# A change to a kernel

A Trainium2 kernel in Tile for eight cores. Each change is traced through the code before it is run; then its result is given, and at the end why.

## The inputs

From the reference program:

~~~python
kernel_name = 'mk_macaron_d1_jaxref_r8_033e99'
~~~

The reference program's inputs, by name, type and shape, before any split over the cores:

~~~text
L0_attn_x: bfloat16 [4, 1024, 128]
L0_attn_norm1_w: bfloat16 [128]
L0_attn_in_proj_w: bfloat16 [548, 128]
L0_attn_conv_w: bfloat16 [288, 4]
L0_attn_conv_b: bfloat16 [288]
L0_attn_A_log: bfloat16 [4, 16]
L0_attn_dt_bias: bfloat16 [4]
L0_attn_D: bfloat16 [4]
L0_attn_out_proj_w: bfloat16 [128, 256]
L0_attn_norm2_w: bfloat16 [128]
L0_attn_gate_w: bfloat16 [352, 128]
L0_attn_up_w: bfloat16 [352, 128]
L0_attn_down_w: bfloat16 [128, 352]
L0_ffn_sw1: bfloat16 [128, 256]
L0_ffn_sw2: bfloat16 [128, 256]
L0_ffn_sw3: bfloat16 [256, 128]
L0_ffn_ew1: bfloat16 [8, 128, 256]
L0_ffn_ew2: bfloat16 [8, 128, 256]
L0_ffn_ew3: bfloat16 [8, 256, 128]
L0_ffn_rw: bfloat16 [128, 8]
L0_ffn_rb: bfloat16 [8]
~~~

## The kernel

This version passes the check below.

~~~python
import numpy as np
import concourse.bass as bass
import concourse.tile as tile
from concourse import mybir
from contextlib import ExitStack
F32 = mybir.dt.float32
BF16 = mybir.dt.bfloat16
U8 = mybir.dt.uint8
AF = mybir.ActivationFunctionType
ALU = mybir.AluOpType
AX = mybir.AxisListType
GROUPS = [list(range(8))]
PI = float(np.pi)
TH_MAX = 190.0
MAGIC = 12582912.0
NH = 256
def input_shard_spec():
    return {"L0_attn_x": (("core_a", "core_b"), "hbm", None)}
def run(*gens):
    gens = list(gens)
    while gens:
        for g in list(gens):
            try:
                next(g)
            except StopIteration:
                gens.remove(g)
def kernel(tc, ins, outs):
    with ExitStack() as st:
        _body(tc, ins, outs, st)
def _body(tc, ins, outs, st):
    nc = tc.nc
    out = outs[0]
    I = {k.replace("L0_attn_", "").replace("L0_ffn_", ""): v[tuple([slice(None)] * len(v.shape))] for k, v in ins.items()}
    cp = st.enter_context(tc.sbuf_pool(name="const", bufs=1))
    wp = st.enter_context(tc.sbuf_pool(name="wts", bufs=1))
    sp = st.enter_context(tc.sbuf_pool(name="act", bufs=1))
    hp = st.enter_context(tc.sbuf_pool(name="hid", bufs=4))
    pp = st.enter_context(tc.psum_pool(name="ps", bufs=2))
    ve, se, ge, te = nc.vector, nc.scalar, nc.gpsimd, nc.tensor
    PB = {"g": 2, "G": 1, "acc": 1, "h1": 2, "h2": 2}
    def ps(tag, name, shape=(128, 512), dt=F32):
        return pp.tile(list(shape), dt, tag=tag, name=name, bufs=PB[tag])
    def S(name, shape, dt=F32):
        return sp.tile(list(shape), dt, name=name)
    def C(name, shape, dt=F32):
        return cp.tile(list(shape), dt, name=name)
    ET = mybir.EngineType
    st.enter_context(tc.manual_schedule(engines={ET.PE, ET.Activation, ET.DVE, ET.Pool}))
    pid = ve.partition_id()
    prev = ve.snap((pid // 2) * 2)
    pidv = ve.snap(pid)
    se.preload_act_table_set("silu_and_others")
    wrm = C("wrm", (128, 512), BF16)
    ve.memset(wrm[:], 1.0)
    def warm(n, tag):
        wps = ps(tag, "wps")
        for _ in range(n):
            te.matmul(wps[:], lhsT=wrm[:, 0:128], rhs=wrm[:], start=True, stop=True)
    warm(8, "g")
    dma = nc.sync.dma_start
    x_sb = [S(f"x_sb{h}", (128, 2, 128), BF16) for h in range(2)]
    xview = I["x"][0].rearrange("(i p) d -> p i d", p=128)
    for h in range(2):
        dma(out=x_sb[h][:], in_=xview[:, 2 * h:2 * h + 2, :])
    ipw = I["in_proj_w"]
    cw_b = C("cw_b", (96, 3, 4), BF16)
    dma(out=cw_b[:], in_=I["conv_w"].rearrange("(j p) k -> p j k", p=96))
    wx = wp.tile([96, 3, 128], BF16, name="wx")
    dma(out=wx[:], in_=ipw[256:544, :].rearrange("(j p) d -> p j d", p=96))
    prm_b = C("prm_b", (128, 4), BF16)
    dma(out=prm_b[:, 0:1], in_=I["norm1_w"].unsqueeze(1))
    rw_b = C("rw_b", (128, 8), BF16)
    dma(out=rw_b[:], in_=I["rw"])
    rb_b = C("rb_b", (128, 8), BF16)
    dma(out=rb_b[:], in_=I["rb"].partition_broadcast(128))
    w1 = wp.tile([128, 9, 256], BF16, name="w1")
    w2 = wp.tile([128, 9, 256], BF16, name="w2")
    w3 = wp.tile([128, 9, 2, 128], BF16, name="w3")
    dma(out=w1[:, 0, :], in_=I["sw1"])
    dma(out=w2[:, 0, :], in_=I["sw2"])
    dma(out=w3[:, 0], in_=I["sw3"].rearrange("(j p) d -> p j d", p=128))
    def load_experts(a, b):
        dma(out=w1[:, 1 + a:1 + b, :], in_=I["ew1"][a:b].rearrange("e p h -> p e h"))
        dma(out=w2[:, 1 + a:1 + b, :], in_=I["ew2"][a:b].rearrange("e p h -> p e h"))
        dma(out=w3[:, 1 + a:1 + b].rearrange("p e j d -> p (e j) d"),
            in_=I["ew3"][a:b].rearrange("e (j p) d -> p (e j) d", p=128))
    load_experts(0, 2)
    load_experts(2, 5)
    load_experts(5, 8)
    cb = C("cb", (1, 288), BF16)
    dma(out=cb[:], in_=I["conv_b"].unsqueeze(0))
    wz = wp.tile([128, 2, 128], BF16, name="wz")
    dma(out=wz[:], in_=ipw[0:256, :].rearrange("(j p) d -> p j d", p=128))
    wd4 = C("wd4", (4, 129), BF16)
    dma(out=wd4[:, 0:128], in_=ipw[544:548, :])
    dma(out=wd4[:, 128:129], in_=I["dt_bias"].unsqueeze(1))
    al64 = C("al64", (64, 1), BF16)
    dma(out=al64[:], in_=I["A_log"].rearrange("h (n o) -> (h n) o", o=1))
    D_b = C("D_b", (128, 4), BF16)
    dma(out=D_b[:], in_=I["D"].partition_broadcast(128))
    dma(out=prm_b[:, 1:2], in_=I["norm2_w"].unsqueeze(1))
    gun = wp.tile([88, 2, 4, 128], BF16, name="gun")
    for q, nm in enumerate(("gate_w", "up_w")):
        dma(out=gun[:, q], in_=I[nm].rearrange("(j p) d -> p j d", p=88))
    dnn = wp.tile([128, 352], BF16, name="dnn")
    dma(out=dnn[:], in_=I["down_w"])
    won = wp.tile([128, 256], BF16, name="won")
    dma(out=won[:], in_=I["out_proj_w"])
    W = type("W", (), {})()
    ones = C("ones", (128, 128))
    ge.memset(ones[:], 1.0)
    mhalf = C("mhalf", (128, 8))
    ge.memset(mhalf[:], -0.5)
    phalf = C("phalf", (128, 8))
    ge.memset(phalf[:], 0.5)
    idf = C("idf", (128, 128))
    ge.affine_select(out=idf[:], in_=ones[:], compare_op=ALU.is_equal, fill=0.0, base=0,
                     pattern=[[-1, 128]], channel_multiplier=1)
    idb = C("idb", (128, 128), BF16)
    rwf = C("rwf", (128, 8))
    rbf = C("rbf", (128, 8))
    def consts_a():
        W.hm = C("hm", (128, 4))
        ge.affine_select(out=W.hm[:], in_=ones[:, 0:4], compare_op=ALU.is_ge, fill=0.0, base=0,
                         pattern=[[-32, 4]], channel_multiplier=1)
        ge.affine_select(out=W.hm[:], in_=W.hm[:], compare_op=ALU.is_ge, fill=0.0, base=31,
                         pattern=[[32, 4]], channel_multiplier=-1)
        W.imr = C("imr", (128, 4))
        ge.affine_select(out=W.imr[:], in_=W.hm[:], compare_op=ALU.is_ge, fill=0.0, base=-16,
                         pattern=[[-32, 4]], channel_multiplier=1)
    def consts_b():
        W.cmu = C("cmu", (128, 4, 4, 32), U8)
        zz = C("zz", (128, 64))
        ge.memset(zz[:], 0.0)
        zv = zz[:].rearrange("p (h n) -> p h n", h=4)
        W.Pm = C("Pm", (128, 4, 2, 16))
        ge.affine_select(out=W.Pm[:, :, 0, :], in_=zv, compare_op=ALU.not_equal, fill=1.0, base=-16,
                         pattern=[[-32, 4], [-1, 16]], channel_multiplier=1)
        ge.affine_select(out=W.Pm[:, :, 1, :], in_=zv, compare_op=ALU.not_equal, fill=-1.0, base=0,
                         pattern=[[-32, 4], [-1, 16]], channel_multiplier=1)
        W.Pb = C("Pb", (128, 128), BF16)
        W.Bm = C("Bm", (128, 4, 16))
        ge.affine_select(out=W.Bm[:], in_=zv, compare_op=ALU.not_equal, fill=1.0, base=-16,
                         pattern=[[-32, 4], [-1, 16]], channel_multiplier=1)
        ge.affine_select(out=W.Bm[:], in_=W.Bm[:], compare_op=ALU.not_equal, fill=1.0, base=0,
                         pattern=[[-32, 4], [-1, 16]], channel_multiplier=1)
        W.par = C("par", (128, 4, 2))
        ge.affine_select(out=W.par[:], in_=ones[:, 0:8].rearrange("p (a b) -> p a b", b=2), compare_op=ALU.not_equal,
                         fill=0.0, base=0, pattern=[[0, 4], [1, 2]], channel_multiplier=0)
        sel4f = C("sel4f", (4, 128))
        ge.affine_select(out=sel4f[:], in_=ones[0:4, :], compare_op=ALU.is_ge, fill=0.0, base=0,
                         pattern=[[1, 128]], channel_multiplier=-32)
        W.sel4 = C("sel4", (4, 128), BF16)
        ge.affine_select(out=W.sel4[:], in_=sel4f[:], compare_op=ALU.is_ge, fill=0.0, base=31,
                         pattern=[[-1, 128]], channel_multiplier=32)
        W.sel64 = C("sel64", (64, 4, 2, 16), BF16)
        W.one = C("oneN", (128, NH))
        W.LL = S("LL", (128, 513))
        W.X = S("X", (128, 513), BF16)
        W.onb = C("onb", (1, 128), BF16)
        W.sc = [S(f"sc{h}", (128, 2, 4, 4, 32), BF16) for h in range(2)]
        W.Kz = [S(f"Kz{h}", (128, 2, 640), BF16) for h in range(2)]
    def consts_c():
        ge.memset(W.one[:], 1.0)
        ge.memset(W.LL[:, 0:1], 0.0)
        ge.memset(W.onb[:], 1.0)
        ge.tensor_copy(out=W.sel64[:], in_=idf[0:64, 0:64].rearrange("p (h o n) -> p h o n", h=4, o=1).to_broadcast([64, 4, 2, 16]))
    def consts_e():
        cmf = C("cmf", (128, 4, 4, 32), BF16)
        ge.affine_select(out=cmf[:], in_=wrm[:].rearrange("p (b h t) -> p b h t", b=4, h=4), compare_op=ALU.is_ge, fill=0.0,
                         base=0, pattern=[[32, 4], [0, 4], [1, 32]], channel_multiplier=-1)
        ge.tensor_copy(out=W.cmu[:], in_=cmf[:])
        for h in range(2):
            ge.memset(W.Kz[h][:], 0.0)
        ge.memset(W.sc[1][:], 0.0)
    def consts_d():
        ve.tensor_copy(out=W.Pb[:], in_=W.Pm[:].rearrange("p h r n -> p (h r n)"))
        W.im1 = C("im1", (128, 1))
        ve.reduce_sum(out=W.im1[:], in_=W.imr[:], axis=AX.X)
        W.im4 = C("im4", (128, 1))
        ve.tensor_scalar(out=W.im4[:], in0=W.im1[:], scalar1=PI / 4, scalar2=None, op0=ALU.mult)
        ve.tensor_copy(out=W.X[:, 0:1], in_=W.im1[:])
        W.odd = C("odd", (128, 1))
        ve.tensor_copy(out=W.odd[:], in_=W.par[:].rearrange("p a b -> p (a b)")[:, bass.ds(pidv, 1)])
        W.hmo = C("hmo", (128, 4))
        ve.tensor_scalar(out=W.hmo[:], in0=W.hm[:], scalar1=W.odd[:], scalar2=None, op0=ALU.mult)
    def rpow(dst, src, tag, eps, mul=1.0):
        n = src.shape[-1]
        t = S(f"rp{tag}", (128, n))
        ve.tensor_scalar(out=t[:], in0=src, scalar1=mul, scalar2=eps, op0=ALU.mult, op1=ALU.add)
        ge.tensor_tensor(out=dst, in0=t[:], in1=mhalf[:, 0:n], op=ALU.pow)
    def stats(src, tag):
        mv = S(f"mv{tag}", (128, 2, 2))
        bs = S(f"bs{tag}", (128, 2, 6))
        for i in range(2):
            ve.bn_stats(out=bs[:, i, :], in_=src[:, i, :])
        for i in range(2):
            ve.bn_aggr(out=mv[:, i, :], in_=bs[:, i, :])
        return mv
    class Half:
        pass
    def front1(src, tag, acc):
        H = Half()
        H.tag = tag
        H.acc, H.first = acc
        mv = stats(src, tag)
        rs = S(f"rs{tag}", (128, 2))
        rpow(rs[:], mv[:, :, 1], tag, 1e-5)
        yield H
        xn = S(f"xn{tag}", (128, 2, 128))
        pT = ps("g", "pT", (128, NH))
        for i in range(2):
            ve.tensor_scalar(out=xn[:, i, :], in0=src[:, i, :], scalar1=mv[:, i, 0:1],
                             scalar2=rs[:, i:i + 1], op0=ALU.subtract, op1=ALU.mult)
            te.transpose(pT[:, 128 * i:128 * i + 128], xn[:, i, :], idf[:])
        yield
        H.xTb = S(f"xTb{tag}", (128, NH), BF16)
        ve.tensor_copy(out=H.xTb[:], in_=pT[:])
        H.xTf = S(f"xTf{tag}", (128, NH))
        se.copy(out=H.xTf[:], in_=pT[:])
        yield
    def router(H):
        tag = H.tag
        pl = ps("g", "pl", (128, 16))
        for i in range(2):
            te.matmul(pl[:, 8 * i:8 * i + 8], lhsT=H.xTf[:, 128 * i:128 * i + 128], rhs=rwf[:], start=True, stop=True)
        yield
        lg = S(f"lg{tag}", (128, 2, 8))
        ve.tensor_tensor(out=lg[:], in0=pl[:].rearrange("p (i e) -> p i e", e=8),
                         in1=rbf[:].unsqueeze(1).to_broadcast([128, 2, 8]), op=ALU.add)
        m8 = S(f"m8{tag}", (128, 2, 8))
        for i in range(2):
            ve.max(out=m8[:, i, :], in_=lg[:, i, :])
        sm = S(f"sm{tag}", (128, 2, 1))
        ve.tensor_tensor(out=sm[:], in0=m8[:, :, 0:1], in1=m8[:, :, 1:2], op=ALU.add)
        df = S(f"df{tag}", (128, 2, 8))
        ve.scalar_tensor_tensor(out=df[:], in0=sm[:].to_broadcast([128, 2, 8]), scalar=-0.5, in1=lg[:],
                                op0=ALU.mult, op1=ALU.add)
        th = S(f"th{tag}", (128, 2, 8))
        se.activation(out=th[:], in_=df[:], func=AF.Tanh)
        mk = S(f"mk{tag}", (128, 2, 8))
        ve.tensor_tensor(out=mk[:], in0=lg[:], in1=m8[:, :, 1:2].to_broadcast([128, 2, 8]), op=ALU.is_ge)
        yield
        ve.tensor_scalar(out=th[:], in0=th[:], scalar1=0.5, scalar2=0.5, op0=ALU.mult, op1=ALU.add)
        H.gt = S(f"gt{tag}", (128, 2, 8), BF16)
        ve.tensor_tensor(out=H.gt[:], in0=th[:], in1=mk[:], op=ALU.mult)
        yield
    def e_gate(H, e):
        if e == 0:
            H.xg = {0: H.xTb}
            return
        G = ps("G", "G", (128, NH))
        for i in range(2):
            te.matmul(G[:, 128 * i:128 * i + 128], lhsT=H.gt[:, i, e - 1:e].to_broadcast([128, 128]),
                      rhs=idb[:], start=True, stop=True)
        Gs = hp.tile([128, NH], BF16, tag="Gs", name="Gs")
        se.copy(out=Gs[:], in_=G[:])
        xg = hp.tile([128, NH], BF16, tag="xg", name="xg")
        ge.tensor_tensor(out=xg[:], in0=H.xTb[:], in1=Gs[:], op=ALU.mult)
        H.xg[e] = xg
    def e_h1(H, e):
        h1 = ps("h1", "h1", (128, 2, NH))
        for j in range(2):
            te.matmul(h1[:, j, :], lhsT=w1[:, e, 128 * j:128 * j + 128], rhs=H.xTb[:], start=True, stop=True)
        s1 = hp.tile([128, 2, NH], BF16, tag="s1", name="s1")
        se.activation(out=s1[:], in_=h1[:], func=AF.Silu)
        H.s1 = getattr(H, "s1", {})
        H.s1[e] = s1
    def e_h2(H, e):
        h2 = ps("h2", "h2", (128, 2, NH))
        for j in range(2):
            te.matmul(h2[:, j, :], lhsT=w2[:, e, 128 * j:128 * j + 128], rhs=H.xg[e][:], start=True, stop=True)
        hb = hp.tile([128, 2, NH], BF16, tag="hb", name="hb")
        ve.tensor_tensor(out=hb[:], in0=h2[:], in1=H.s1[e][:], op=ALU.mult)
        H.hb = getattr(H, "hb", {})
        H.hb[e] = hb
    def e_out(H, e):
        for j in range(2):
            for i in range(2):
                te.matmul(H.acc[:, i, :], lhsT=H.hb[e][:, j, 128 * i:128 * i + 128], rhs=w3[:, e, j, :],
                          start=(H.first and e == 0 and j == 0 and i == 0), stop=(e == 8 and j == 1), skip_group_check=True)
    def moe_seq(HA, HB):
        return [(HA, 0), (HB, 0)] + [(HA, e) for e in range(1, 9)] + [(HB, e) for e in range(1, 9)]
    def moe_steps(seq, k0):
        n = len(seq)
        for k in range(k0, n + 1):
            for off, fn in ((3, e_gate), (1, e_h1), (0, e_h2), (-1, e_out)):
                if 0 <= k + off < n:
                    fn(*seq[k + off])
            yield k
    def moe_start(HA, HB, fb_, pr):
        seq = moe_seq(HA, HB)
        ra, rb = router(HA), router(HB)
        e_gate(HA, 0)
        e_h1(HA, 0)
        next(ra)
        run(fb_)
        e_gate(HB, 0)
        next(pr, None)
        next(ra)
        e_h1(HB, 0)
        next(rb)
        e_h2(HA, 0)
        run(ra)
        next(rb)
        for k in (2, 3, 4):
            e_gate(*seq[k])
        e_h2(HB, 0)
        e_out(HA, 0)
        run(rb)
        e_h1(*seq[2])
        return seq
    def prep():
        prm = C("prm", (128, 2))
        ge.tensor_copy(out=prm[:, 0:1], in_=prm_b[:, 0:1])
        n1, n2 = prm[:, 0:1], prm[:, 1:2]
        W.WU = wp.tile([128, 4, 288], BF16, name="WU")
        cw = C("cw", (96, 3, 4))
        ge.tensor_copy(out=cw[:], in_=cw_b[:])
        wxs = wp.tile([96, 4, 3, 128], BF16, name="wxs")
        for k in range(4):
            for j in range(3):
                se.mul(out=wxs[:, k, j, :], in_=wx[:, j, :], mul=cw[:, j, k:k + 1])
        yield
        wb = []
        for k in range(4):
            b = ps(("h2", "h2", "g", "g")[k], "wu", (128, 288))
            for j in range(3):
                te.matmul(b[:, 96 * j:96 * j + 96], lhsT=wxs[:, k, j, :], rhs=idb[0:96, 0:96], start=True, stop=True)
            wb.append(b)
            if k == 1:
                yield
                for q in range(2):
                    se.mul(out=W.WU[:, q, :], in_=wb[q][:], mul=n1)
                yield
        yield
        ve.tensor_scalar(out=W.WU[:, 2, :], in0=wb[2][:], scalar1=n1, scalar2=None, op0=ALU.mult)
        yield
        ve.tensor_scalar(out=W.WU[:, 3, :], in0=wb[3][:], scalar1=n1, scalar2=None, op0=ALU.mult)
        yield
        W.WZ = wp.tile([128, 384], BF16, name="WZ")
        b = ps("g", "wzp", (128, 386))
        for j in range(2):
            te.matmul(b[:, 128 * j:128 * j + 128], lhsT=wz[:, j, :], rhs=idb[:], start=True, stop=True)
        te.matmul(b[:, 256:384], lhsT=wd4[:, 0:128], rhs=W.sel4[:], start=True, stop=True)
        te.matmul(b[:, 384:385], lhsT=W.sel4[:], rhs=wd4[:, 128:129], start=True, stop=True)
        te.matmul(b[:, 385:386], lhsT=W.sel64[:].rearrange("p h r n -> p (h r n)"), rhs=al64[:], start=True, stop=True)
        yield
        se.mul(out=W.WZ[:], in_=b[:, 0:384], mul=n1)
        W.rowp = C("rowp", (128, 2))
        ve.tensor_copy(out=W.rowp[:], in_=b[:, 384:386])
        W.nA = C("nA", (128, 1))
        ve.tensor_scalar(out=W.nA[:], in0=W.rowp[:, 1:2], scalar1=-1.0, scalar2=None, op0=ALU.mult)
        W.WG = wp.tile([128, 2, 352], BF16, name="WG")
        W.WD = wp.tile([128, 3, 128], BF16, name="WD")
        W.WO = wp.tile([128, 2, 128], BF16, name="WO")
        W.DI = wp.tile([128, 4, 4, 32], BF16, name="DI")
        ge.tensor_copy(out=prm[:, 1:2], in_=prm_b[:, 1:2])
        yield
        for q in range(2):
            b = ps("g", "wg", (128, 352))
            for j in range(4):
                te.matmul(b[:, 88 * j:88 * j + 88], lhsT=gun[:, q, j, :], rhs=idb[0:88, 0:88], start=True, stop=True)
            yield
            ve.tensor_scalar(out=W.WG[:, q, :], in0=b[:], scalar1=n2, scalar2=None, op0=ALU.mult)
        b = ps("g", "wdo", (128, 640), BF16)
        for j in range(2):
            te.transpose(b[:, 128 * j:128 * j + 128], won[:, 128 * j:128 * j + 128], idb[:])
            te.transpose(b[:, 256 + 128 * j:256 + 128 * j + 128], dnn[:, 128 * j:128 * j + 128], idb[:])
        te.transpose(b[0:96, 512:640], dnn[:, 256:352], idb[:])
        yield
        ve.tensor_copy(out=W.WO[:], in_=b[:, 0:256].rearrange("p (j d) -> p j d", j=2))
        yield
        ve.tensor_copy(out=W.WD[:, 0:2, :], in_=b[:, 256:512].rearrange("p (j d) -> p j d", j=2))
        ve.tensor_copy(out=W.WD[0:96, 2, :], in_=b[0:96, 512:640])
        ge.tensor_tensor(out=W.DI[:], in0=idf[:].rearrange("p (b o t) -> p b o t", b=4, o=1).to_broadcast([128, 4, 4, 32]),
                         in1=D_b[:].rearrange("p (a h o) -> p a h o", a=1, o=1).to_broadcast([128, 4, 4, 32]), op=ALU.mult)
        yield
    accT = ps("acc", "acc1", (128, 2, 2, 128))
    fa, fb_ = front1(x_sb[0], "a0", (accT[:, 0], True)), front1(x_sb[1], "a1", (accT[:, 1], False))
    pr = prep()
    consts_a()
    HA = next(fa)
    HB = next(fb_)
    ve.tensor_copy(out=idb[:], in_=idf[:])
    ve.tensor_copy(out=rwf[:], in_=rw_b[:])
    ve.tensor_copy(out=rbf[:], in_=rb_b[:])
    next(pr)
    next(fa)
    next(fb_)
    next(pr)
    consts_b()
    run(fa)
    consts_c()
    seq1 = moe_start(HA, HB, fb_, pr)
    x1 = [None, None]
    xl = [None, None]
    xrT = S("xrT", (128, 515), BF16)
    M = [Half(), Half()]
    def m1(h, acc):
        x1[h] = S(f"x1_{h}", (128, 2, 128))
        ve.scalar_tensor_tensor(out=x1[h][:], in0=acc[:], scalar=0.5, in1=x_sb[h][:], op0=ALU.mult, op1=ALU.add)
        mv = stats(x1[h], f"b{h}")
        rr = S(f"rr{h}", (128, 2))
        rpow(rr[:], mv[:, :, 1], f"b2{h}", 1e-11, 1.0 + 1e-6)
        yield
        xr = S(f"xr{h}", (128, 2, 128), BF16)
        pT = ps("g", "pTb", (128, NH), BF16)
        for i in range(2):
            ve.tensor_scalar(out=xr[:, i, :], in0=x1[h][:, i, :], scalar1=mv[:, i, 0:1],
                             scalar2=rr[:, i:i + 1], op0=ALU.subtract, op1=ALU.mult)
        yield
        for i in range(2):
            te.transpose(pT[:, 128 * i:128 * i + 128], xr[:, i, :], idb[:])
        yield
        if h == 1:
            M[h].hsend = S("hsend", (128, 4), BF16)
            ve.tensor_copy(out=M[h].hsend[:], in_=pT[:, NH - 4:NH])
        ve.tensor_copy(out=xrT[:, 3 + NH * h:3 + NH * h + NH], in_=pT[:])
        yield
        rl = S(f"rl{h}", (128, 2))
        rpow(rl[:], mv[:, :, 1], f"b1{h}", 1e-5)
        xl[h] = S(f"xl{h}", (128, 2, 128))
        for i in range(2):
            ge.tensor_scalar(out=xl[h][:, i, :], in0=x1[h][:, i, :], scalar1=mv[:, i, 0:1],
                             scalar2=rl[:, i:i + 1], op0=ALU.subtract, op1=ALU.mult)
        yield
    ubc = [S(f"ubc{h}", (128, 2, 288), BF16) for h in range(2)]
    Um = [S(f"Um{h}", (128, 4, 2, 256), BF16) for h in range(2)]
    def p_u(h, i, tag):
        pu = ps(tag, "pu", (128, 288))
        for k in range(4):
            c0 = 128 * (2 * h + i) + k
            te.matmul(pu[:], lhsT=xrT[:, c0:c0 + 128], rhs=W.WU[:, k, :], start=(k == 0), stop=False)
        te.matmul(pu[:], lhsT=W.onb[:], rhs=cb[:], start=False, stop=True)
        return pu
    def m_z(h, tag="h2"):
        m = M[h]
        pz = ps(tag, "pz", (128, 2, NH))
        for j in range(2):
            te.matmul(pz[:, j, :], lhsT=W.WZ[:, 128 * j:128 * j + 128], rhs=xrT[:, 3 + NH * h:3 + NH * h + NH], start=True, stop=True)
        m.sz = S(f"sz{h}", (128, 2, NH), BF16)
        se.activation(out=m.sz[:], in_=pz[:], func=AF.Silu)
    pdt = [None, None]
    ev = [S(f"ev{h}", (128, NH)) for h in range(2)]
    def m_dt(h):
        pdt[h] = ps("g", "pdt", (128, NH))
        te.matmul(pdt[h][:], lhsT=W.WZ[:, 256:384], rhs=xrT[:, 3 + NH * h:3 + NH * h + NH], start=True, stop=True)
        ve.tensor_scalar(out=ev[h][:], in0=pdt[h][:], scalar1=W.rowp[:, 0:1], scalar2=40.0, op0=ALU.add, op1=ALU.min)
    bcx = S("bcx", (128, 4, 32))
    bc1 = S("bc1", (128, 32))
    def um_act(h, i, pu):
        for b in range(4):
            se.activation(out=Um[h][:, b, i], in_=pu[:, 0:256], func=AF.Silu, scale=W.hm[:, b:b + 1])
    def after_a():
        g = m1(0, HA.acc)
        next(g)
        yield
        yield
        next(g)
        yield
        next(g)
        yield
        next(g)
        yield
        pu = p_u(0, 1, "g")
        m_dt(0)
        yield
        run(g)
        se.activation(out=bcx[:, 1, :], in_=pu[:, 256:288], func=AF.Silu)
        se.activation(out=ubc[0][:, 1, :], in_=pu[:], func=AF.Silu)
        yield
        m_z(0)
        yield
    ag = after_a()
    for k in moe_steps(seq1, 2):
        if k == 2:
            consts_d()
        if 2 <= k:
            next(pr, None)
        if k >= 11:
            next(ag, None)
        if k == 15:
            consts_e()
    run(ag)
    run(pr)
    mx = m1(1, HB.acc)
    LL, X = W.LL, W.X
    tht = [S(f"tht{h}", (128, NH)) for h in range(2)]
    l1 = [S(f"l1{h}", (128, NH)) for h in range(2)]
    tau = [S(f"tau{h}", (128, NH)) for h in range(2)]
    ph = [S(f"ph{h}", (128, NH)) for h in range(2)]
    kk = [S(f"kk{h}", (128, NH)) for h in range(2)]
    eQ = [S(f"eQ{h}", (128, NH), BF16) for h in range(2)]
    eK = [S(f"eK{h}", (128, NH), BF16) for h in range(2)]
    dQ = [S(f"dQ{h}", (128, 8, 32)) for h in range(2)]
    dK = [S(f"dK{h}", (128, 8, 32)) for h in range(2)]
    mid = S("mid", (128, 16, 1))
    sA = C("sA", (128, 1))
    if True:
        next(mx)
        warm(8, "G")
        se.preload_act_table_set("natural_log_exp_and_others")
        se.activation(out=sA[:], in_=W.rowp[:, 1:2], func=AF.Exp, scale=0.5)
        def dt_a(h):
            se.activation(out=ev[h][:], in_=ev[h][:], func=AF.Exp)
            se.activation(out=ev[h][:], in_=ev[h][:], func=AF.Ln, bias=1.0)
            ve.scalar_tensor_tensor(out=tht[h][:], in0=pdt[h][:], scalar=W.rowp[:, 0:1], in1=ev[h][:], op0=ALU.add, op1=ALU.max)
            ve.tensor_scalar(out=tht[h][:], in0=tht[h][:], scalar1=sA[:], scalar2=TH_MAX, op0=ALU.mult, op1=ALU.min)
        def dt_b(h):
            se.activation(out=l1[h][:], in_=tht[h][:], func=AF.Square)
            se.activation(out=l1[h][:], in_=l1[h][:], func=AF.Ln, bias=1.0)
            o = NH * h
            ve.tensor_tensor_scan(out=LL[:, 1 + o:1 + o + NH], data0=W.one[:], data1=l1[h][:],
                                  initial=(0.0 if h == 0 else LL[:, o:o + 1]), op0=ALU.mult, op1=ALU.add)
            LLv = LL[:, 1 + o:1 + o + NH].rearrange("p (c t) -> p c t", t=32)
            LLe = LL[:, o:o + NH].rearrange("p (c t) -> p c t", t=32)
            if h == 0:
                yield
            mv_ = LLv[:, :, 15:16].to_broadcast([128, 8, 32])
            ve.tensor_tensor(out=dQ[h][:], in0=LLv, in1=mv_, op=ALU.subtract)
            ge.tensor_tensor(out=dK[h][:], in0=LLe, in1=mv_, op=ALU.subtract)
            ve.tensor_copy(out=mid[:, 8 * h:8 * h + 8], in_=LLv[:, :, 15:16])
            yield
        def dt_c(h):
            se.activation(out=eQ[h][:], in_=dQ[h][:].rearrange("p c t -> p (c t)"), func=AF.Exp, scale=-0.5)
            se.activation(out=eK[h][:], in_=dK[h][:].rearrange("p c t -> p (c t)"), func=AF.Exp, scale=0.5, bias=W.nA[:])
            ge.tensor_tensor(out=eK[h][:], in0=eK[h][:], in1=tht[h][:], op=ALU.mult)
        dt_a(0)
        next(mx)
        next(mx)
        next(mx)
        m_dt(1)
        hall = S("hall", (128, 8, 4), BF16)
        with tc.collective(replica_groups=GROUPS, shared_outs=[hall[:]], sems=1) as cc:
            (recv,) = cc.sems
            inc = cc.remote_dma_broadcast_einops(hall[:], M[1].hsend[:], remote_sem=recv, repeat="R p f -> S p R f")
            cc.wait_inc(recv, inc, acquire=[hall[:]])
        b0 = dt_b(0)
        next(b0)
        pus = {}
        for ti in (2, 3):
            pus[ti] = p_u(1, ti - 2, "h1")
        ve.tensor_scalar(out=xrT[:, 0:3], in0=hall[:].rearrange("p r f -> p (r f)")[:, bass.ds(prev * 4 + 1, 3)],
                         scalar1=W.odd[:], scalar2=None, op0=ALU.mult)
        pus[0] = p_u(0, 0, "h2")
        dt_a(1)
        run(b0)
        dt_c(0)
        ebx = S("ebx", (128, 3, 32))
        slot = {2: 0, 3: 1, 0: 2}
        run(dt_b(1))
        for ti in (2, 3, 0):
            se.activation(out=ebx[:, slot[ti], :], in_=pus[ti][:, 256:288], func=AF.Exp, scale=-1.0)
        se.activation(out=ebx[:], in_=ebx[:], func=AF.Ln, bias=1.0)
        se.activation(out=ebx[:], in_=ebx[:], func=AF.Exp, scale=-1.0)
        dt_c(1)
        for ti in (2, 3, 0):
            ve.tensor_tensor(out=bcx[:, ti, :], in0=pus[ti][:, 256:288], in1=ebx[:, slot[ti], :], op=ALU.mult)
        bcv = bcx[:].rearrange("p i (r n) -> p i r n", r=2)
        sq = S("sq", (128, 4, 2, 16))
        ve.tensor_tensor(out=sq[:], in0=bcv, in1=bcv, op=ALU.mult)
        ss = S("ss", (128, 8))
        ve.tensor_reduce(out=ss[:].rearrange("p (i r) -> p i r", i=4), in_=sq[:], axis=AX.X, op=ALU.add)
        ge.tensor_tensor(out=ss[:], in0=ss[:], in1=phalf[:], op=ALU.pow)
        run(mx)
        da = S("da", (128, 16))
        ve.tensor_tensor(out=da[:, 0:15], in0=mid[:, 1:16, 0], in1=mid[:, 0:15, 0], op=ALU.subtract)
        ve.tensor_tensor(out=da[:, 15:16], in0=LL[:, 512:513], in1=mid[:, 15:16, 0], op=ALU.subtract)
        ea = S("ea", (128, 16))
        em = S("em", (128, 16, 1))
        se.activation(out=em[:], in_=mid[:], func=AF.Exp, scale=-0.5)
        se.activation(out=ea[:], in_=da[:], func=AF.Exp, scale=-0.5)
        se.preload_act_table_set("sigmoid_and_others")
        for h in range(2):
            se.activation(out=ev[h][:], in_=l1[h][:], func=AF.Sigmoid, scale=-0.5)
        abig = [S(f"abig{h}", (128, 64, 8)) for h in range(2)]
        for h in range(2):
            ge.memset(abig[h][:, :, 7:8], 0.0)
            ge.tensor_copy(out=abig[h][:, :, 0:7], in_=ea[:, 8 * h:8 * h + 7].unsqueeze(1).to_broadcast([128, 64, 7]))
        for h in range(2):
            ve.tensor_tensor(out=tau[h][:], in0=tht[h][:], in1=ev[h][:], op=ALU.mult)
            se.activation(out=tau[h][:], in_=tau[h][:], func=AF.Arctan)
        ve.tensor_scalar(out=ss[:], in0=ss[:], scalar1=1e-6, scalar2=None, op0=ALU.add)
        ve.reciprocal(out=ss[:], in_=ss[:])
        bcn = S("bcn", (128, 4, 2, 16), BF16)
        ve.tensor_tensor(out=bcn[:], in0=bcv, in1=ss[:].rearrange("p (i r o) -> p i r o", r=2, o=1).to_broadcast([128, 4, 2, 16]), op=ALU.mult)
        bcr = S("bcr", (128, 2, 4, 8, 16), BF16)
        for r in range(2):
            ve.tensor_copy(out=bcr[:, r], in_=bcn[:, :, r, :].unsqueeze(2).to_broadcast([128, 4, 8, 16]))
        pbc = [None, None]
        for h in range(2):
            pbc[h] = ps("g", "pbc", (128, 2, NH))
            for r in range(2):
                for i in range(2):
                    te.matmul(pbc[h][:, r, 128 * i:128 * i + 128], lhsT=bcr[:, r, 2 * h + i].rearrange("p a b -> p (a b)"), rhs=idb[:], start=True, stop=True)
        se.preload_act_table_set("silu_and_others")
        warm(9, "G")
        for h in range(2):
            ve.tensor_tensor_scan(out=ph[h][:], data0=W.one[:], data1=tau[h][:],
                                  initial=(W.im4[:] if h == 0 else ph[0][:, NH - 1:NH]), op0=ALU.mult, op1=ALU.add)
        for h in range(2):
            ve.tensor_scalar(out=kk[h][:], in0=ph[h][:], scalar1=1.0 / PI, scalar2=MAGIC, op0=ALU.mult, op1=ALU.add)
        for h in range(2):
            ve.tensor_scalar(out=kk[h][:], in0=kk[h][:], scalar1=MAGIC, scalar2=None, op0=ALU.subtract)
        for h in range(2):
            ve.scalar_tensor_tensor(out=kk[h][:], in0=ph[h][:], scalar=1.0 / PI, in1=kk[h][:], op0=ALU.mult, op1=ALU.subtract)
        BT = [S(f"BT{h}", (128, NH), BF16) for h in range(2)]
        for h in range(2):
            ve.tensor_tensor(out=BT[h][:], in0=pbc[h][:, 0], in1=eK[h][:], op=ALU.mult)
        CT = [S(f"CT{h}", (128, NH), BF16) for h in range(2)]
        Qbd = [S(f"Qbd{h}", (128, 4, NH), BF16) for h in range(2)]
        Kd = [S(f"Kd{h}", (128, NH), BF16) for h in range(2)]
        QF = [S(f"QF{h}", (128, 8, 32), BF16) for h in range(2)]
        KT = [S(f"KT{h}", (128, 2, 128), BF16) for h in range(2)]
        Hst = [S(f"Hst{h}", (128, 64, 8), BF16) for h in range(2)]
        tE = [S(f"tE{h}", (128, 64)) for h in range(2)]
        pI, pK = [None, None], [None, None]
        def k_a(h):
            o = NH * h
            se.activation(out=X[:, 1 + o:1 + o + NH], in_=kk[h][:], func=AF.Sin, scale=2.0 * PI * 0.9999998)
            px = ps(("G", "acc")[h], "px", (128, NH))
            te.matmul(px[:], lhsT=W.Pb[:], rhs=X[:, o:o + NH], start=True, stop=True)
            ve.tensor_tensor(out=Kd[h][:], in0=px[:], in1=BT[h][:], op=ALU.mult)
            pK[h] = ps(("h2", "G")[h], "pK", (128, NH), BF16)
            for i in range(2):
                te.transpose(pK[h][:, 128 * i:128 * i + 128], Kd[h][:, 128 * i:128 * i + 128], idb[:])
        def k_b(h):
            se.copy(out=KT[h][:].rearrange("p i r -> p (i r)"), in_=pK[h][:])
        def k_c(h):
            pI[h] = ps(("h2", "acc")[h], "pI", (128, 64, 8))
            for i in range(2):
                for hd in range(4):
                    te.matmul(pI[h][32 * hd:32 * hd + 32, :, 4 * i:4 * i + 4].rearrange("p d c -> p c d"),
                              lhsT=KT[h][:, i, 32 * hd:32 * hd + 32], rhs=Um[h][:, :, i, 64 * hd:64 * hd + 64],
                              start=True, stop=True, skip_group_check=True)
        def k_z(h):
            for i in range(2):
                ge.tensor_copy(out=W.Kz[h][:, i].rearrange("p (b x) -> p b x", x=160)[:, :, 0:32],
                               in_=Kd[h][:, 128 * i:128 * i + 128].rearrange("p (b t) -> p b t", b=4))
        def q_a(h, eng):
            o = NH * h
            eng.tensor_tensor(out=CT[h][:], in0=pbc[h][:, 1], in1=eQ[h][:], op=ALU.mult)
            eng.tensor_tensor(out=CT[h][:], in0=CT[h][:], in1=X[:, 1 + o:1 + o + NH], op=ALU.mult)
        def q_b(h, hds, eng):
            for hd in hds:
                if eng is se:
                    se.mul(out=Qbd[h][:, hd, :], in_=CT[h][:], mul=W.hm[:, hd:hd + 1])
                else:
                    eng.tensor_scalar(out=Qbd[h][:, hd, :], in0=CT[h][:], scalar1=W.hm[:, hd:hd + 1], scalar2=None, op0=ALU.mult)
        def q_f(h):
            ge.tensor_tensor(out=QF[h][:], in0=CT[h][:].rearrange("p (c t) -> p c t", t=32),
                             in1=em[:, 8 * h:8 * h + 8].to_broadcast([128, 8, 32]), op=ALU.mult)
        def scan(h):
            ve.tensor_tensor_scan(out=Hst[h][:].rearrange("p d c -> p (d c)"), data0=pI[h][:].rearrange("p d c -> p (d c)"),
                                  data1=abig[h][:].rearrange("p d c -> p (d c)"), initial=0.0, op0=ALU.add, op1=ALU.mult)
            ve.tensor_tensor(out=tE[h][:], in0=Hst[h][:, :, 6], in1=pI[h][:, :, 7], op=ALU.add)
        psc = {}
        def s_a(h, i):
            psc[h, i] = p = ps(("g", "h1")[h], "psc", (128, 4, 4, 32))
            te.matmul(p[:].rearrange("p b h t -> p (b h t)"), lhsT=idb[:], rhs=W.DI[:].rearrange("p b h t -> p (b h t)"), start=True, stop=False,
                      skip_group_check=True)
            for b in range(4):
                t0 = 128 * i + 32 * b
                te.matmul(p[:, b], lhsT=W.Kz[h][:, i, 128 * b:128 * b + 128], rhs=Qbd[h][:, :, t0:t0 + 32], start=False, stop=(b == 3), skip_group_check=True)
        def s_b(h, i):
            if h == 0:
                se.copy(out=W.sc[h][:, i].rearrange("p b h t -> p (b h t)"), in_=psc[h, i][:].rearrange("p b h t -> p (b h t)"))
                ge.affine_select(out=W.sc[h][:, i], in_=W.sc[h][:, i], compare_op=ALU.is_ge, fill=0.0,
                                 base=0, pattern=[[32, 4], [0, 4], [1, 32]], channel_multiplier=-1)
            else:
                ve.copy_predicated(out=W.sc[h][:, i].rearrange("p b h t -> p (b h t)"), mask=W.cmu[:].rearrange("p b h t -> p (b h t)"),
                                   data=psc[h, i][:].rearrange("p b h t -> p (b h t)"))
        po = [None, None]
        def o_loc(h, i):
            if i == 0:
                po[h] = ps(("G", "h2")[h], "po", (128, 2, NH))
            for hd in range(4):
                g, q = divmod(hd, 2)
                te.matmul(po[h][64 * q:64 * q + 64, g, 128 * i:128 * i + 128], lhsT=ubc[h][:, i, 64 * hd:64 * hd + 64],
                          rhs=W.sc[h][:, i, :, hd, :], start=(g == 0 and i == 0), stop=False, skip_group_check=True)
        def o_st(h):
            for c in range(8 * h, 8 * h + 8):
                if c == 0:
                    continue
                t0 = 32 * (c - 8 * h)
                for q in range(2):
                    te.matmul(po[h][64 * q:64 * q + 64, :, t0:t0 + 32], lhsT=Hst[(c - 1) // 8][:, :, (c - 1) % 8],
                              rhs=Qbd[h][:, q:4:2, t0:t0 + 32], start=False, stop=False, skip_group_check=True)
        def um_dve(h, i):
            for b in range(4):
                ve.tensor_scalar(out=Um[h][:, b, i], in0=ubc[h][:, i, 0:256], scalar1=W.hm[:, b:b + 1], scalar2=None, op0=ALU.mult)
        um_dve(0, 1)
        se.activation(out=ubc[0][:, 0, :], in_=pus[0][:], func=AF.Silu)
        k_a(0)
        um_act(1, 0, pus[2])
        um_dve(0, 0)
        k_a(1)
        xe = S("xe", (128, 2))
        pe_ = ps("h2", "pe_", (128, 1))
        te.matmul(pe_[:], lhsT=W.Pb[:], rhs=X[:, 512:513], start=True, stop=True)
        k_b(0)
        k_z(0)
        k_z(1)
        q_a(0, ve)
        k_c(0)
        um_act(1, 1, pus[3])
        k_b(1)
        scan(0)
        k_c(1)
        se.copy(out=xe[:, 0:1], in_=pe_[:])
        se.copy(out=xe[:, 1:2], in_=X[:, 512:513])
        q_b(0, (2, 3), se)
        q_f(0)
        ve.scalar_tensor_tensor(out=pI[1][:, :, 0], in0=tE[0][:], scalar=ea[:, 7:8], in1=pI[1][:, :, 0], op0=ALU.mult, op1=ALU.add)
        scan(1)
        Rt = S("Rt", (128, 4, 2, 16))
        for r in range(2):
            ge.tensor_scalar(out=Rt[:, :, r, :], in0=W.Bm[:], scalar1=xe[:, r:r + 1], scalar2=None, op0=ALU.mult)
        Es = S("Es", (128, 64))
        ve.tensor_scalar(out=Es[:], in0=tE[1][:], scalar1=ea[:, 15:16], scalar2=None, op0=ALU.mult)
        q_b(0, (0, 1), ve)
        s_a(0, 0)
        pR = ps("acc", "pR", (128, 64))
        te.matmul(pR[:], lhsT=Rt[:].rearrange("p h r n -> p (h r n)"), rhs=Es[:], start=True, stop=True)
        ssend = S("ssend", (128, 64), BF16)
        ve.tensor_copy(out=ssend[:], in_=pR[:])
        q_a(1, ve)
        s_a(0, 1)
        sall = S("sall", (128, 8, 64), BF16)
        with tc.collective(replica_groups=GROUPS, shared_outs=[sall[:]], sems=1) as cc:
            (recv,) = cc.sems
            inc = cc.remote_dma_broadcast_einops(sall[:], ssend[:], remote_sem=recv, repeat="R p f -> S p R f")
            cc.wait_inc(recv, inc, acquire=[sall[:]])
        for i in range(2):
            s_b(0, i)
        q_b(1, (2, 3), se)
        for i in range(2):
            se.activation(out=ubc[1][:, i, :], in_=pus[2 + i][:], func=AF.Silu)
        q_b(1, (0, 1), ve)
        ve.tensor_scalar(out=Hst[0][:, :, 7], in0=tE[0][:], scalar1=ea[:, 7:8], scalar2=None, op0=ALU.mult)
        q_f(1)
        for i in range(2):
            s_a(1, i)
        for i in range(2):
            o_loc(0, i)
        o_st(0)
        m_z(1, "acc")
        for i in range(2):
            s_b(1, i)
        sin_ = S("sin_", (128, 4, 64), BF16)
        sv = S("sv", (128, 1, 64), BF16)
        ve.tensor_copy(out=sv[:, 0, :], in_=sall[:].rearrange("p r f -> p (r f)")[:, bass.ds(prev * 64, 64)])
        ve.tensor_tensor(out=sin_[:], in0=sv[:].to_broadcast([128, 4, 64]), in1=W.hmo[:].unsqueeze(2).to_broadcast([128, 4, 64]), op=ALU.mult)
        for i in range(2):
            o_loc(1, i)
        o_st(1)
    accT = ps("acc", "acc2", (128, 2, 2, 128))
    def chain(h):
        m = M[h]
        for g in range(2):
            te.matmul(po[h][:, g, :], lhsT=sin_[:, 2 * g:2 * g + 2, :].rearrange("p a b -> p (a b)"), rhs=QF[h][:].rearrange("p c t -> p (c t)"),
                      start=False, stop=True, skip_group_check=True)
        gz = S(f"gz{h}", (128, 2, NH), BF16)
        ve.tensor_tensor(out=gz[:], in0=po[h][:], in1=m.sz[:], op=ALU.mult)
        yield
        pho = ps("g", "pho", (128, 2, 128))
        for i in range(2):
            for g in range(2):
                te.matmul(pho[:, i, :], lhsT=gz[:, g, 128 * i:128 * i + 128], rhs=W.WO[:, g, :],
                          start=(i == 0 and g == 0), stop=(i == 1 and g == 1))
        hh = S(f"hh{h}", (128, 2, 128))
        ve.tensor_tensor(out=hh[:], in0=pho[:], in1=xl[h][:], op=ALU.add)
        yield
        hss = S(f"hss{h}", (128, 2))
        hsq = S(f"hsq{h}", (128, 2, 128))
        for i in range(2):
            se.activation(out=hsq[:, i, :], in_=hh[:, i, :], func=AF.Square, accum_out=hss[:, i:i + 1])
        rh = S(f"rh{h}", (128, 2))
        rpow(rh[:], hss[:], f"h{h}", 1e-6, 1.0 / 128)
        yield
        hn = S(f"hn{h}", (128, 2, 128), BF16)
        pT2 = ps("g", "pT2", (128, NH), BF16)
        for i in range(2):
            ve.tensor_scalar(out=hn[:, i, :], in0=hh[:, i, :], scalar1=rh[:, i:i + 1], scalar2=None, op0=ALU.mult)
            te.transpose(pT2[:, 128 * i:128 * i + 128], hn[:, i, :], idb[:])
        xh = S(f"xh{h}", (128, 2, 128))
        ge.tensor_tensor(out=xh[:], in0=x1[h][:], in1=hh[:], op=ALU.add)
        yield
        hnT = S(f"hnT{h}", (128, NH), BF16)
        ve.tensor_copy(out=hnT[:], in_=pT2[:])
        yield
        fs = S(f"fs{h}", (128, 3, NH), BF16)
        fbb = S(f"fbb{h}", (128, 3, NH), BF16)
        for j0, nj, n in ((0, 2, 128), (2, 1, 96)):
            pg = ps("h1", "pg", (128, nj, NH))
            pu = ps("h2", "pup", (128, nj, NH))
            for j in range(nj):
                c0 = 128 * (j0 + j)
                te.matmul(pg[0:n, j, :], lhsT=W.WG[:, 0, c0:c0 + n], rhs=hnT[:], start=True, stop=True)
            se.activation(out=fs[0:n, j0:j0 + nj, :], in_=pg[0:n], func=AF.Silu)
            for j in range(nj):
                c0 = 128 * (j0 + j)
                te.matmul(pu[0:n, j, :], lhsT=W.WG[:, 1, c0:c0 + n], rhs=hnT[:], start=True, stop=True)
            ve.tensor_tensor(out=fbb[0:n, j0:j0 + nj, :], in0=pu[0:n], in1=fs[0:n, j0:j0 + nj, :], op=ALU.mult)
        yield
        pd = ps("g", "pd", (128, 2, 128))
        for i in range(2):
            for j in range(3):
                n = 128 if j < 2 else 96
                te.matmul(pd[:, i, :], lhsT=fbb[0:n, j, 128 * i:128 * i + 128], rhs=W.WD[0:n, j, :],
                          start=(i == 0 and j == 0), stop=(i == 1 and j == 2))
        m.x2 = S(f"x2{h}", (128, 2, 128))
        ve.tensor_tensor(out=m.x2[:], in0=pd[:], in1=xh[:], op=ALU.add)
        yield
        f = front1(m.x2, f"c{h}", (accT[:, h], h == 0))
        m.H = next(f)
        yield
        for _ in f:
            yield
    ca, cb_ = chain(0), chain(1)
    next(ca)
    next(ca)
    while True:
        try:
            next(ca)
        except StopIteration:
            break
        next(cb_)
    HA, HB = M[0].H, M[1].H
    seq2 = moe_start(HA, HB, cb_, iter(()))
    ov = out.rearrange("b (s h i p) d -> h p (b s) i d", s=2, h=2, p=128)
    def final(h, acc):
        fin = S(f"fin{h}", (128, 2, 128), BF16)
        ve.scalar_tensor_tensor(out=fin[:], in0=acc[:], scalar=0.5, in1=M[h].x2[:], op0=ALU.mult, op1=ALU.add)
        fall = S(f"fall{h}", (128, 8, 256), BF16)
        with tc.collective(replica_groups=GROUPS, shared_outs=[fall[:]], sems=1) as cc:
            (recv,) = cc.sems
            inc = cc.remote_dma_broadcast_einops(fall[:], fin[:].rearrange("p i d -> p (i d)"), remote_sem=recv, repeat="R p f -> S p R f")
            cc.wait_inc(recv, inc, acquire=[fall[:]])
        for r in range(8):
            dma(out=ov[h][:, r], in_=fall[:, r, :].rearrange("p (i d) -> p i d", i=2))
    for k in moe_steps(seq2, 2):
        if k == 11:
            final(0, HA.acc)
    final(1, HB.acc)
~~~

## The check

Each version is built for the chip and then run in the instruction-level simulator with its race detector on. The run must end, and the outputs must be finite and agree with the reference within bounds. A version can fail by a data race, a semaphore race, a deadlock, NaN or inf, wrong values, a read of memory that it has not written, or a refusal by the build. The simulator fills memory that was never written with NaN and refuses most reads of bytes that still belong to an earlier tile. Tile gives a tile its slot at its first write; tiles of one tag take their slots in the order in which the code first writes them, while other ready work may be reordered; a deadlock over slots is found when the kernel is built.

## Change 1, to the kernel above

~~~diff
--- before.py
+++ after.py
@@ -296,9 +296,9 @@
         next(ra)
         run(fb_)
         e_gate(HB, 0)
-        next(pr, None)
         next(ra)
         e_h1(HB, 0)
+        next(pr, None)
         next(rb)
         e_h2(HA, 0)
         run(ra)
@@ -307,6 +307,7 @@
             e_gate(*seq[k])
         e_h2(HB, 0)
         e_out(HA, 0)
+        next(pr, None)
         run(rb)
         e_h1(*seq[2])
         return seq
@@ -315,12 +316,9 @@
         ge.tensor_copy(out=prm[:, 0:1], in_=prm_b[:, 0:1])
         n1, n2 = prm[:, 0:1], prm[:, 1:2]
         W.WU = wp.tile([128, 4, 288], BF16, name="WU")
-        cw = C("cw", (96, 3, 4))
-        ge.tensor_copy(out=cw[:], in_=cw_b[:])
         wxs = wp.tile([96, 4, 3, 128], BF16, name="wxs")
         for k in range(4):
-            for j in range(3):
-                se.mul(out=wxs[:, k, j, :], in_=wx[:, j, :], mul=cw[:, j, k:k + 1])
+            ge.tensor_tensor(out=wxs[:, k], in0=wx[:], in1=cw_b[:, :, k:k + 1].to_broadcast([96, 3, 128]), op=ALU.mult)
         yield
         wb = []
         for k in range(4):
@@ -388,11 +386,10 @@
     next(pr)
     next(fa)
     next(fb_)
-    next(pr)
+    run(fa)
+    seq1 = moe_start(HA, HB, fb_, pr)
     consts_b()
-    run(fa)
     consts_c()
-    seq1 = moe_start(HA, HB, fb_, pr)
     x1 = [None, None]
     xl = [None, None]
     xrT = S("xrT", (128, 515), BF16)
@@ -663,30 +660,26 @@
             for b in range(4):
                 t0 = 128 * i + 32 * b
                 te.matmul(p[:, b], lhsT=W.Kz[h][:, i, 128 * b:128 * b + 128], rhs=Qbd[h][:, :, t0:t0 + 32], start=False, stop=(b == 3), skip_group_check=True)
+        def s_c(h, i):
+            ge.affine_select(out=W.sc[h][:, i], in_=W.sc[h][:, i], compare_op=ALU.is_ge, fill=0.0,
+                             base=0, pattern=[[32, 4], [0, 4], [1, 32]], channel_multiplier=-1)
         def s_b(h, i):
-            if h == 0:
-                se.copy(out=W.sc[h][:, i].rearrange("p b h t -> p (b h t)"), in_=psc[h, i][:].rearrange("p b h t -> p (b h t)"))
-                ge.affine_select(out=W.sc[h][:, i], in_=W.sc[h][:, i], compare_op=ALU.is_ge, fill=0.0,
-                                 base=0, pattern=[[32, 4], [0, 4], [1, 32]], channel_multiplier=-1)
-            else:
-                ve.copy_predicated(out=W.sc[h][:, i].rearrange("p b h t -> p (b h t)"), mask=W.cmu[:].rearrange("p b h t -> p (b h t)"),
-                                   data=psc[h, i][:].rearrange("p b h t -> p (b h t)"))
+            ve.copy_predicated(out=W.sc[h][:, i].rearrange("p b h t -> p (b h t)"), mask=W.cmu[:].rearrange("p b h t -> p (b h t)"),
+                               data=psc[h, i][:].rearrange("p b h t -> p (b h t)"))
         po = [None, None]
+        def o_st(h):
+            po[h] = ps(("G", "h2")[h], "po", (128, 2, NH))
+            c0 = max(1, 8 * h)
+            for c in range(c0, 8 * h + 8):
+                t0 = 32 * (c - 8 * h)
+                for q in range(2):
+                    te.matmul(po[h][64 * q:64 * q + 64, :, t0:t0 + 32], lhsT=Hst[(c - 1) // 8][:, :, (c - 1) % 8],
+                              rhs=Qbd[h][:, q:4:2, t0:t0 + 32], start=(c == c0), stop=False, skip_group_check=True)
         def o_loc(h, i):
-            if i == 0:
-                po[h] = ps(("G", "h2")[h], "po", (128, 2, NH))
             for hd in range(4):
                 g, q = divmod(hd, 2)
                 te.matmul(po[h][64 * q:64 * q + 64, g, 128 * i:128 * i + 128], lhsT=ubc[h][:, i, 64 * hd:64 * hd + 64],
-                          rhs=W.sc[h][:, i, :, hd, :], start=(g == 0 and i == 0), stop=False, skip_group_check=True)
-        def o_st(h):
-            for c in range(8 * h, 8 * h + 8):
-                if c == 0:
-                    continue
-                t0 = 32 * (c - 8 * h)
-                for q in range(2):
-                    te.matmul(po[h][64 * q:64 * q + 64, :, t0:t0 + 32], lhsT=Hst[(c - 1) // 8][:, :, (c - 1) % 8],
-                              rhs=Qbd[h][:, q:4:2, t0:t0 + 32], start=False, stop=False, skip_group_check=True)
+                          rhs=W.sc[h][:, i, :, hd, :], start=False, stop=False, skip_group_check=True)
         def um_dve(h, i):
             for b in range(4):
                 ve.tensor_scalar(out=Um[h][:, b, i], in0=ubc[h][:, i, 0:256], scalar1=W.hm[:, b:b + 1], scalar2=None, op0=ALU.mult)
@@ -701,60 +694,64 @@
         te.matmul(pe_[:], lhsT=W.Pb[:], rhs=X[:, 512:513], start=True, stop=True)
         k_b(0)
         k_z(0)
-        k_z(1)
         q_a(0, ve)
         k_c(0)
         um_act(1, 1, pus[3])
         k_b(1)
+        k_z(1)
         scan(0)
+        ve.tensor_tensor(out=CT[1][:], in0=pbc[1][:, 1], in1=eQ[1][:], op=ALU.mult)
         k_c(1)
         se.copy(out=xe[:, 0:1], in_=pe_[:])
         se.copy(out=xe[:, 1:2], in_=X[:, 512:513])
-        q_b(0, (2, 3), se)
+        Rt = S("Rt", (128, 4, 2, 16))
+        for r in range(2):
+            ge.tensor_scalar(out=Rt[:, :, r, :], in0=W.Bm[:], scalar1=xe[:, r:r + 1], scalar2=None, op0=ALU.mult)
+        q_b(0, (3, 2, 1, 0), se)
+        ge.tensor_tensor(out=CT[1][:], in0=CT[1][:], in1=X[:, 1 + NH:1 + 2 * NH], op=ALU.mult)
         q_f(0)
         ve.scalar_tensor_tensor(out=pI[1][:, :, 0], in0=tE[0][:], scalar=ea[:, 7:8], in1=pI[1][:, :, 0], op0=ALU.mult, op1=ALU.add)
         scan(1)
-        Rt = S("Rt", (128, 4, 2, 16))
-        for r in range(2):
-            ge.tensor_scalar(out=Rt[:, :, r, :], in0=W.Bm[:], scalar1=xe[:, r:r + 1], scalar2=None, op0=ALU.mult)
+        s_a(0, 0)
+        s_a(0, 1)
         Es = S("Es", (128, 64))
         ve.tensor_scalar(out=Es[:], in0=tE[1][:], scalar1=ea[:, 15:16], scalar2=None, op0=ALU.mult)
-        q_b(0, (0, 1), ve)
-        s_a(0, 0)
         pR = ps("acc", "pR", (128, 64))
         te.matmul(pR[:], lhsT=Rt[:].rearrange("p h r n -> p (h r n)"), rhs=Es[:], start=True, stop=True)
         ssend = S("ssend", (128, 64), BF16)
+        for i in range(2):
+            se.copy(out=W.sc[0][:, i].rearrange("p b h t -> p (b h t)"), in_=psc[0, i][:].rearrange("p b h t -> p (b h t)"))
+            if i == 0:
+                s_c(0, 0)
+        for i in range(2):
+            se.activation(out=ubc[1][:, i, :], in_=pus[2 + i][:], func=AF.Silu)
         ve.tensor_copy(out=ssend[:], in_=pR[:])
-        q_a(1, ve)
-        s_a(0, 1)
         sall = S("sall", (128, 8, 64), BF16)
         with tc.collective(replica_groups=GROUPS, shared_outs=[sall[:]], sems=1) as cc:
             (recv,) = cc.sems
             inc = cc.remote_dma_broadcast_einops(sall[:], ssend[:], remote_sem=recv, repeat="R p f -> S p R f")
             cc.wait_inc(recv, inc, acquire=[sall[:]])
-        for i in range(2):
-            s_b(0, i)
+        s_c(0, 1)
+        q_f(1)
+        q_b(1, (0, 1), ve)
         q_b(1, (2, 3), se)
-        for i in range(2):
-            se.activation(out=ubc[1][:, i, :], in_=pus[2 + i][:], func=AF.Silu)
-        q_b(1, (0, 1), ve)
-        ve.tensor_scalar(out=Hst[0][:, :, 7], in0=tE[0][:], scalar1=ea[:, 7:8], scalar2=None, op0=ALU.mult)
-        q_f(1)
-        for i in range(2):
-            s_a(1, i)
+        m_z(1, "g")
+        o_st(0)
         for i in range(2):
             o_loc(0, i)
-        o_st(0)
-        m_z(1, "acc")
-        for i in range(2):
-            s_b(1, i)
         sin_ = S("sin_", (128, 4, 64), BF16)
         sv = S("sv", (128, 1, 64), BF16)
         ve.tensor_copy(out=sv[:, 0, :], in_=sall[:].rearrange("p r f -> p (r f)")[:, bass.ds(prev * 64, 64)])
         ve.tensor_tensor(out=sin_[:], in0=sv[:].to_broadcast([128, 4, 64]), in1=W.hmo[:].unsqueeze(2).to_broadcast([128, 4, 64]), op=ALU.mult)
         for i in range(2):
-            o_loc(1, i)
-        o_st(1)
+            s_a(1, i)
+        ve.tensor_scalar(out=Hst[0][:, :, 7], in0=tE[0][:], scalar1=ea[:, 7:8], scalar2=None, op0=ALU.mult)
+        def rest_b():
+            for i in range(2):
+                s_b(1, i)
+            o_st(1)
+            for i in range(2):
+                o_loc(1, i)
     accT = ps("acc", "acc2", (128, 2, 2, 128))
     def chain(h):
         m = M[h]
@@ -820,6 +817,7 @@
             yield
     ca, cb_ = chain(0), chain(1)
     next(ca)
+    rest_b()
     next(ca)
     while True:
         try:
~~~

### Trace

1. The hunks, in order.
 - `moe_start`: one `next(pr, None)` moves from before the second `next(ra)` to after `e_h1(HB, 0)`, and another is added after `e_out(HA, 0)`. Tags touched through `prep`: `h2`, `g`.
 - `prep`: `cw` and twelve `se.mul` give way to four `ge.tensor_tensor` writing `wxs[:, k]`.
 - Body: the second `next(pr)` before `moe_start` is deleted, and `consts_b()` and `consts_c()` move behind `moe_start`.
 - `s_b` splits into `s_c` and a predicated copy. `o_st` now allocates `po` and carries the start flag, and `o_loc` has `start=False`.
 - Middle section: `k_z(1)`, `Rt`, `q_b(0)`, the CT[1] products, `s_a(0, *)`, the `sc[0]` copies, and `m_z(1, "g")` in place of `"acc"`.
 - `rest_b` is called after the first `next(ca)`.

2. The `wxs` product. `in0=wx[:]` is [96, 3, 128] bf16. `cw_b[:, :, k:k + 1].to_broadcast([96, 3, 128])` is [96, 3, 1] widened over 128. The output `wxs[:, k]` is [96, 3, 128]. All operands are in SBUF, so GpSimd may use them. `cw_b` and `wx` are written by DMA under those names, and `cw` has no reader left. The four trips k=0..3 cover all of `wxs`. This one closes.

3. Which parts of `prep` run at which call? The yields give this.
 - Call 1 ends after the `wxs` products.
 - Call 2 runs k=0 and k=1: `ps(("h2", "h2", "g", "g")[k], "wu", (128, 288))` plus matmuls, and it stops at the first `yield` under `if k == 1`.
 - Call 3 issues `se.mul(out=W.WU[:, q, :], in_=wb[q][:], mul=n1)` for q=0,1 and stops.
 - Call 4 takes the two `g` tiles.
 
 So between calls 2 and 3 both `wu` tiles are written and have no reader issued yet. `PB` gives `h2` 2 slots.

4. Where the calls fall. Before the change, calls 1 and 2 came before `moe_start`, and call 3 came before `next(ra)`, ahead of `e_h2(HA, 0)`. The readers of both `wu` tiles thus stood before the next `h2` tile. Afterwards only call 1 precedes `moe_start`. Inside, call 2 follows `e_h1(HB, 0)`, then come `next(rb)`, `e_h2(HA, 0)`, `run(ra)`, `next(rb)`, three `e_gate`, `e_h2(HB, 0)`, `e_out(HA, 0)`, and only then call 3.

5. Do the `h2` slots last? The writes of tag `h2` in code order are wu0 (slot 0), wu1 (slot 1), then `h2 = ps("h2", "h2", (128, 2, NH))` of `e_h2(HA, 0)`, the third. It needs slot 0. Slot 0 is released when all accessors of wu0 are done, and its only reader is the `se.mul` for q=0 in call 3. The first h2 matmul on TensorE therefore waits for that `se.mul`.

6. Can the `se.mul` run first? Its own operands are ready: wu0 from earlier matmuls, and `prm` from Pool in call 1. What stands before it on ScalarE matters. The kernel enters `tc.manual_schedule(engines={ET.PE, ET.Activation, ET.DVE, ET.Pool})`, which by its name and arguments holds these four queues to the written order, and the Trainium skill says ScalarE's queue is strict FIFO. In written order ScalarE has, ahead of call 3, the three `se.copy(out=Gs[:], in_=G[:])` from `for k in (2, 3, 4): e_gate(*seq[k])`. These read G for (HA, 1), (HA, 2), (HA, 3).

7. What do those copies wait for? G is written by `te.matmul(G[:, 128 * i:...], lhsT=H.gt[...])` on TensorE, written after the matmuls of `e_h2(HA, 0)`. The skill says matmuls start and complete in program order on TensorE; only weight loads are pulled ahead. So the chain is: h2 matmul of (HA, 0) waits for slot 0; slot 0 waits for `se.mul` q=0; that stands behind the Gs copy of (HA, 1); that copy waits for a G matmul behind the h2 matmul. The chain returns to its start.

8. Would a looser reading save it? If ScalarE work could be reordered, the ready `se.mul` could pass the Gs copies. The printed `manual_schedule` names Activation and PE, which speaks against that. The builder's inner rule is not printed.

9. `consts_b` and `consts_c` after `moe_start`. Calls 2 and 3 use `idb`, `wxs`, `wb` and `n1`, nothing from `W` except `W.WU`, made in `prep`. `W.sel4` is first read several calls later, in the steps loop. `W.Pm` and `W.par` are read in `consts_d` at k == 2, after both. These close.

10. Accumulation in `po`. For h=0, c0=1, so start is set at t0=32 for q=0 and q=1. Each clears the bank's bits on its own two quadrants. c=2..7 add or overwrite their own columns. Columns 0:32 are first written by `o_loc(0, 0)` with clear bits, hence overwrite. For h=1, c0=8 reads `Hst[0][:, :, 7]`, written by VectorE before `rest_b()`. No partial sum is cleared.

11. Later slots. `m_z(1, "g")` follows pbc0, pbc1, psc00, psc01. pbc1's last reader is the CT[1] product after `scan(0)`, and psc00 is read by the `se.copy` issued before `m_z`. psc for h=1 in `h1` needs pus[2] and pus[3], whose last readers, the `ubc[1]` activations, stand earlier on ScalarE. pR in `acc` follows pI[1], last read in `scan(1)`. No second cycle appears.

12. The new CT[1] product on Pool reads CT[1] and X, both SBUF, written earlier by VectorE and ScalarE; Tile adds the waits. `rest_b` runs before `chain(1)` first reads `po[1]`. These are orderly.

13. Weighing: steps 2, 9, 10, 11 and 12 close. Steps 5 to 7 leave a cycle over two `h2` slots near the start of the kernel, in the written order of PE and ScalarE, independent of data and timing. The forecast is that slot allocation reports a deadlock at build; the only doubt is step 8.

Verdict before the run: it deadlocks (chance of passing: 8 in 100).

### Result

The version deadlocked.

~~~text
concourse.bass_interp.DeadlockException: Deadlock detected!
Tile h2_278 (needed by I-279, InstMatmult from kernel.py::272) is waiting for a slot of tag 'h2' (without tag= or offset=, a tile's tag is its name) of pool 'ps' (bufs=2); all of that tag's slots are held by wu_267, wu_271.
If the tiles on a line above must be live at the same time, raise bufs= for their tag or give some of them another tag.
Core 0, ins I-280, InstMatmult from kernel.py::272 deadlocked waiting for instruction I-279, InstMatmult from kernel.py::272 to start in instruction I-280
Core 0, ins I-282, InstTensorTensor from kernel.py::274 deadlocked waiting for instruction I-280, InstMatmult from kernel.py::272 to complete in instruction I-282
Core 0, ins I-282, InstTensorTensor from kernel.py::274 deadlocked waiting for instruction I-279, InstMatmult from kernel.py::272 to complete in instruction I-282
Core 0, ins I-283, InstTensorScalarPtr from kernel.py::244 deadlocked waiting for instruction I-282, InstTensorTensor from kernel.py::274 to start in instruction I-283
Core 0, ins I-285, InstTensorTensor from kernel.py::246 deadlocked waiting for instruction I-283, InstTensorScalarPtr from kernel.py::244 to complete in instruction I-285
Core 0, ins I-287, InstTensorTensor from kernel.py::229 deadlocked waiting for instruction I-285, InstTensorTensor from kernel.py::246 to start in instruction I-287
Core 0, ins I-289, InstMax from kernel.py::233 deadlocked waiting for instruction I-287, InstTensorTensor from kernel.py::229 to complete in instruction I-289
Core 0, ins I-290, InstMax from kernel.py::233 deadlocked waiting for instruction I-287, InstTensorTensor from kernel.py::229 to complete in instruction I-290
Core 0, ins I-290, InstMax from kernel.py::233 deadlocked waiting for instruction I-289, InstMax from kernel.py::233 to start in instruction I-290
Core 0, ins I-292, InstTensorTensor from kernel.py::235 deadlocked waiting for instruction I-289, In
~~~

## Trying a fix

Steps 5 to 7 found this: h2_278, needed by I-279 in `e_h2(HA, 0)`, waits while wu_267 and wu_271 hold both `h2` slots. A repair must issue call 3 of `prep`, their only readers, before `e_h2(HA, 0)`; call 2 can keep its new place.

~~~diff
--- before.py
+++ after.py
@@ -301,4 +301,5 @@
         next(pr, None)
         next(rb)
+        next(pr, None)
         e_h2(HA, 0)
         run(ra)
@@ -308,5 +309,4 @@
         e_h2(HB, 0)
         e_out(HA, 0)
-        next(pr, None)
         run(rb)
         e_h1(*seq[2])
~~~

The two `se.mul` now stand ahead of the three `Gs` copies on ScalarE and need only earlier matmuls and `prm`, so both slots come free before the first expert `h2` tile. Three `prep` calls still precede the step loop, so its later `g` tiles keep their order. The risk is a second fault in the rewritten middle section, which this deadlock hid; the order of its slots and the start flags of `po` look sound. Chance of passing: 87 in 100.

The patched version passed the check.

The run confirms that with call 3 of `prep` ahead of `e_h2(HA, 0)` the version passes; it was not run on a chip. The patch cures the fault for the check and gives up only the late place of call 3. "A repair must issue call 3" there is too strong: by the code, both calls could instead follow `e_out(HA, 0)`, where the readers of the earlier `h2` tiles are already written. No run tried that.

## Why change 1 failed

The rule, from the code and the message: under a fixed queue order, a slot's last reader must not stand, on its own queue, behind work that depends on the tile that reuses the slot. Before the change, calls 2 and 3 of `prep` both stood before `e_h2(HA, 0)`, so the two `se.mul` that free the `wu` tiles were written before the next `h2` tile.

On a chip. The build stops while the instructions are being ordered, so no program exists and nothing reaches a chip.

The trace in hindsight. Steps 5 to 7 decided it, and they hold. Step 7 traces the cycle through the first `Gs` copy; the second router's Tanh stands earlier on the same queue and, by the code, waits through the VectorE chain for the same h2 matmul. That link is missing, not wrong. Step 8 rested on the unprinted inner rule of `manual_schedule`; the result settles that the ready `se.mul` did not pass the earlier ScalarE work. Steps 2 and 9 to 12 concern lines that the patched version keeps and that passed with it; of what step 9 names, only the place of call 3 was changed.

To carry over. When generator steps are moved under a manual schedule, count the tiles of each tag in written order and check that every slot's last reader is written before the tile that reuses the slot, or at least that neither any reader of the slot's old tile nor anything ahead of that reader on its own queue depends on the new tile.
